# A change to a kernel

A Trainium2 kernel in raw Bass. Each change is traced through the code before it is run; then its result is given, and at the end why.

## The inputs

From the reference program:

~~~python
kernel_name = 'mk_conv_attn_hybrid_d4_conv_nchw96_76cf2a'
~~~

The reference program's inputs, by name, type and shape:

~~~text
x: float32 [64, 96, 28, 28]
L0_conv_r_w1: float32 [24, 96]
L0_conv_r_b1: float32 [24]
L0_conv_r_w2: float32 [4, 24]
L0_conv_r_b2: float32 [4]
L0_conv_exp_w: float32 [576, 96]
L0_conv_bn1_g: float32 [576]
L0_conv_bn1_b: float32 [576]
L0_conv_bn1_m: float32 [576]
L0_conv_bn1_v: float32 [576]
L0_conv_dw_w: float32 [4, 576, 5, 5]
L0_conv_bn2_g: float32 [576]
L0_conv_bn2_b: float32 [576]
L0_conv_bn2_m: float32 [576]
L0_conv_bn2_v: float32 [576]
L0_conv_se_w1: float32 [24, 576]
L0_conv_se_b1: float32 [24]
L0_conv_se_w2: float32 [576, 24]
L0_conv_se_b2: float32 [576]
L0_conv_pw_w: float32 [4, 96, 576]
L0_conv_bn3_g: float32 [96]
L0_conv_bn3_b: float32 [96]
L0_conv_bn3_m: float32 [96]
L0_conv_bn3_v: float32 [96]
L1_conv_w1: float32 [192, 96]
L1_conv_b1: float32 [192]
L1_conv_w2: float32 [96, 192]
L1_conv_b2: float32 [96]
L1_conv_ln_w: float32 [96]
L1_conv_ln_b: float32 [96]
L2_attn_w1: float32 [192, 96]
L2_attn_bn1_gamma: float32 [192]
L2_attn_bn1_beta: float32 [192]
L2_attn_bn1_mean: float32 [192]
L2_attn_bn1_var: float32 [192]
L2_attn_r: float32 [192, 192]
L2_attn_i: float32 [192, 192]
L2_attn_rb: float32 [192]
L2_attn_ib: float32 [192]
L2_attn_w2: float32 [96, 192]
L2_attn_bn2_gamma: float32 [96]
L2_attn_bn2_beta: float32 [96]
L2_attn_bn2_mean: float32 [96]
L2_attn_bn2_var: float32 [96]
L2_ffn_W1: float32 [384, 96]
L2_ffn_b1: float32 [384]
L2_ffn_W2: float32 [96, 384]
L2_ffn_b2: float32 [96]
L3_attn_Wqkv: float32 [96, 288]
L3_attn_bqkv: float32 [288]
L3_attn_Wff: float32 [96, 96]
L3_attn_bff: float32 [96]
L3_ffn_W1: float32 [384, 96]
L3_ffn_b1: float32 [384]
L3_ffn_W2: float32 [96, 384]
L3_ffn_b2: float32 [96]
~~~

## The kernel

This version passes the check below. Parts that the changes do not touch are left out, as marked.

~~~python
import concourse.bass as bass
from concourse import mybir
from contextlib import ExitStack
F32 = mybir.dt.float32
F16 = mybir.dt.float16
F8 = mybir.dt.float8e5
ALU = mybir.AluOpType
ACT = mybir.ActivationFunctionType
AX = mybir.AxisListType
IMAGES, C, H, W = 64, 96, 28, 28
T = H * W
HALF = T // 2
TROWS = 4
TT = TROWS * W
NT = T // TT
EXPERTS, HID, K5, PAD = 4, 6 * C, 5, 2
RED = C // 4
HP, WP = H + 2 * PAD, W + 2 * PAD
NG = 3
ND = (HID - 64 * NG) // 128
NS = ND + NG
PAIRS = H // 2
REACH = PAD + 1
NMAT = REACH * K5
RAD, TOPK = 3, 8
WIN = (TROWS + RAD + TROWS) * W
FH = 2 * C
NF = T // 2 + 1
FT = 99
NFT = -(-NF // FT)
KT = HALF // 4
QH = 4 * C
NQ = QH // 128
NEG, PICKED = -1.0e9, 4.0
NORM_SHIFT = 16
def window(t):
    first = max(0, TROWS * t - TROWS) * W
    last = min(H, TROWS * t + TROWS + RAD) * W
    return first, last - first
def build(nc, io, out):
    with ExitStack() as ctx:
        def sb(name, shape, dt=F32):
            return ctx.enter_context(nc.sbuf_tensor(name, shape, dt))
        PA = ctx.enter_context(nc.psum_tensor("PA", [128, 2, 512], F32))
        PB = ctx.enter_context(nc.psum_tensor("PB", [128, 2, 512], F32))
        PC = ctx.enter_context(nc.psum_tensor("PC", [128, 2, 512], F32))
        PD = ctx.enter_context(nc.psum_tensor("PD", [128, 2, 512], F32))
# ... lines 48 to 85 left out
        x1 = sb("x1", [C, T])
# ... lines 87 to 132 left out
        U = sb("U", [FT, 2 * NFT, C])
# ... lines 134 to 150 left out
        def halves(a):
            return a.rearrange("p (b t) -> p b t", b=2)
        def pair(p, rows=C):
            return p[0:rows, :, 0:HALF]
        s_load = ctx.enter_context(nc.semaphore("constants_loaded"))
        s_first = ctx.enter_context(nc.semaphore("first_image_loaded"))
        s_set = ctx.enter_context(nc.semaphore("dve_setup"))
        s_act = ctx.enter_context(nc.semaphore("act_setup"))
        s_pool = ctx.enter_context(nc.semaphore("pool_setup"))
        with nc.Block() as block:
            @block.sync
            def _(sp):
                sp.dma_start(xcur[:], io["x"][0]).then_inc(s_first, 16)
                for name in CONSTS:
                    to = cst[name] if name in SETUP_ONLY else cst[name][:]
                    sp.dma_start(to, io[name]).then_inc(s_load, 16)
                sp.wait_ge(s_first, 16)
            @block.gpsimd
            def _(gp):
                steps = 0
                for tile, value in ((h1[:], 0.0), (h1g[:], 0.0), (xl[:], 0.0), (xl[C:C + 1, :, 0:HALF], 1.0), (xl2[C:C + 1, :], 1.0)):
                    gp.memset(tile, value).then_inc(s_pool, 1)
                    steps += 1
                    gp.wait_ge(s_pool, steps)
                gp.wait_ge(s_load, 16 * len(CONSTS))
                for l in (0, 1):
                    for quantised, w in ((w1q[l], cst[f"q{l}_w1"]), (w2q[l], cst[f"q{l}_w2"])):
                        gp.tensor_copy(quantised[:], w, saturate=False).then_inc(s_pool, 1)
                        steps += 1
                        gp.wait_ge(s_pool, steps)
            norms = [("bn1", bn1, 1e-3), ("bn2", bn2, 1e-3), ("bn3", bn3, 1e-3), ("bnf", bnf, 1e-5), ("bnw", bnw, 1e-5)]
            @block.scalar
            def _(act):
                for n, (name, to, eps) in enumerate(norms):
                    act.wait_ge(s_set, 2 + n)
                    act.activation(to[:, 1, :], to[:, 0, :], ACT.Sqrt).then_inc(s_act, 1)
            @block.vector
            def _(dve):
                dve.memset(eps5[:], 1e-5)
                dve.memset(shiftb[:], 0.5 * NORM_SHIFT * 0.6931471805599453).then_inc(s_set, 1)
                count = 1
                dve.wait_ge(s_load, 16 * len(CONSTS))
                for name, to, eps in norms:
                    dve.tensor_scalar(to[:, 0, :], cst[name][:, 3, :], eps, None, ALU.add).then_inc(s_set, 1)
                    count += 1
                def step(ins):
                    nonlocal count
                    ins.then_inc(s_set, 1)
                    count += 1
                    dve.wait_ge(s_set, count)
                for n, (name, to, eps) in enumerate(norms):
                    src = cst[name]
                    r = src.shape[0]
                    dve.wait_ge(s_act, n + 1)
                    step(dve.reciprocal(to[:, 0, :], to[:, 1, :]))
                    step(dve.tensor_tensor(to[:, 0, :], to[:, 0, :], src[:, 0, :], ALU.mult))
                    f = fold_t[0:r, 0:src.shape[2]]
                    step(dve.tensor_tensor(f, src[:, 2, :], to[:, 0, :], ALU.mult))
                    step(dve.tensor_tensor(to[:, 1, :], src[:, 1, :], f, ALU.subtract))
                step(dve.tensor_tensor(wf1[:], cst["f_w1"], bnw[:, 0, :], ALU.mult))
                step(dve.tensor_copy(wf1[C:C + 1, :], bnw[C:C + 1, 1, :]))
                for l in (0, 1):
                    step(dve.tensor_copy(bq8[:, l, 0:NQ], cst[f"q{l}_b1"][:], saturate=False))
                    step(dve.tensor_copy(bq8[0:C, l, NQ:NQ + 1], cst[f"q{l}_b2"][:], saturate=False))
                    step(dve.tensor_copy(b1q[l][:], bq8[:, l, 0:NQ]))
                    step(dve.tensor_copy(b2q[l][:], bq8[0:C, l, NQ:NQ + 1]))
        names = SEMS
        sems = [ctx.enter_context(nc.semaphore(n)) for n in names]
        ready = dict(zip(names, sems))
        numbers = sorted(s.num for s in sems)
        clear = range(numbers[0], numbers[-1] + 1)
        assert len(clear) == len(sems)
        def rows_of(ap, parity):
            return ap.rearrange("p (y s x) -> p s y x", s=2, x=W)[:, parity]
        def one_pass(i, a, b, c, nxt=True, store=True):
            def expansion_bank(j):
                return (PA, PC)[j // 2 % 2][:, j % 2, 0:HALF]
            with nc.Block(no_gpsimd_drain=True) as block:
                @block.sync
                def _(sp):
                    if store:
                        sp.dma_start(out[bass.ds(i - 3, 1)].rearrange("o c t -> (o c) t"), xw[:]).then_inc(ready["stored"], 16)
                    if a and nxt:
                        sp.wait_ge(ready["x_shifted"], 1)
                        sp.dma_start(xcur[:], io["x"][bass.ds(i + 1, 1)].rearrange("o c t -> (o c) t"))\
                          .then_inc(ready["x_loaded"], 16)
                        sp.wait_ge(ready["x_loaded"], 16)
                    if store:
                        sp.wait_ge(ready["stored"], 16)
                @block.tensor
                def _(pe):
                    conv_done = [0]
                    def product(dst, lhsT, rhs, start=True, stop=True):
                        for hf in (0, 1):
                            m = pe.matmul(dst[0:lhsT.shape[1], hf, 0:HALF], lhsT, rhs[:, hf * HALF:(hf + 1) * HALF],
                                          start=start, stop=stop)
                        return m
                    def conv(count):
                        for k in range(conv_done[0], min(conv_done[0] + count, NG * NMAT) if a else 0):
                            g, m = divmod(k, NMAT)
                            if m == 0 and g >= 2:
                                pe.wait_ge(ready["matrices"], g - 1)
                                pe.wait_ge(ready["conv_kept"], g - 1)
                            blk, dx = divmod(m, K5)
                            ins = pe.matmul(PA[:, g % 2, 0:HALF], wmat[:, g % 2, m].rearrange("p s c -> p (s c)"),
                                            h1g[:, g, blk:blk + PAIRS, dx:dx + W], start=(m == 0), stop=(m == NMAT - 1))
                            if m == NMAT - 1:
                                ins.then_inc(ready["conv_pe"], 1)
                            conv_done[0] += 1
                    def route():
                        if not nxt:
                            return
                        if a:
                            pe.wait_ge(ready["conv_kept"], 2)
                        pe.wait_ge(ready["pooled"], 1)
                        pe.matmul(PA[0:RED, 1, 0:128], cst["r_w1"][:], pool[:, 0:1].to_broadcast([C, 128]),
                                  start=True, stop=True).then_inc(ready["router_h"], 1)
                        pe.wait_ge(ready["router_relu"], 1)
                        pe.matmul(PA[:, 1, 0:EXPERTS], hdn[:], cst["r_w2"][:], start=True, stop=True)\
                          .then_inc(ready["router_logits"], 1)
                    def expand(js):
                        for j in js if nxt else ():
                            if j == 0:
                                if a:
                                    pe.wait_ge(ready["x_loaded"], 16)
                                    pe.wait_ge(ready["conv_kept"], NG)
                                pe.wait_ge(ready["logits_read"], 1)
                            if j == 2 and b:
                                pe.wait_ge(ready["U"], 4)
                            if j >= 4:
                                pe.wait_ge(ready["expanded"], j - 3)
                            dst = expansion_bank(j)
                            if j < 2 * ND:
                                ins = pe.matmul(dst, cst["exp_w"][:, j // 2 * 128:j // 2 * 128 + 128],
                                                xcur[:, j % 2 * HALF:(j % 2 + 1) * HALF], start=True, stop=True)
                            else:
                                c0 = 128 * ND + 64 * (j - 2 * ND)
                                for r in (0, 1):
                                    ins = pe.matmul(dst[64 * r:64 * r + 64, :], cst["exp_w"][:, c0:c0 + 64],
                                                    rows_of(xcur[:], r), start=True, stop=True)
                            ins.then_inc(ready["expand"], 1)
                    def excite():
                        if not a:
                            return
                        if b:
                            pe.wait_ge(ready["attn_out"], 2)
                        pe.wait_ge(ready["dw_out"], NS)
                        for n in range(NS):
                            m = pe.matmul(PB[0:RED, 0, 0:1], cst["se_w1"][:, n, :], ssum[:, n:n + 1],
                                          start=(n == 0), stop=(n == NS - 1))
                        m.then_inc(ready["se_h"], 1)
                        pe.wait_ge(ready["se_z"], 1)
                        for n in range(NS):
                            m = pe.matmul(PB[0:128, 1, n:n + 1], cst["se_w2"][:, n * 128:(n + 1) * 128], z[:], start=True, stop=True)
                        m.then_inc(ready["se_logit"], 1)
                    def project(rows):
                        for r in rows if a else ():
                            pe.wait_ge(ready["wps"], 1)
                            for n in range(NS):
                                if n < ND:
                                    w, data = wps[:, n, :], rows_of(acc[:, n, :], r)
                                else:
                                    w, data = wps[64 * r:64 * r + 64, n, :], accg[64 * r:64 * r + 64, n - ND, :]
                                m = pe.matmul(PB[0:C, r, 0:HALF], w, data, start=(n == 0), stop=(n == NS - 1))
                            m.then_inc(ready["pw"], 1)
                    def centre(tag, src):
                        product(PD, cst["centre"][:], src).then_inc(ready[tag + "_centred"], 1)
                    def variance(tag):
                        pe.wait_ge(ready[tag + "_squared"], 2)
                        product(PD, cst["mean"][:], sq2[:]).then_inc(ready[tag + "_var"], 1)
                    def hidden(l, n):
                        if n == 0:
                            pe.wait_ge(ready[f"ffn{l}_normed"], 1)
                        else:
                            pe.wait_ge(ready[f"ffn{l}_h16"], n)
                        product(PD, w1q[l][:, n * 128:(n + 1) * 128], xq[:]).then_inc(ready[f"ffn{l}_h"], 1)
                    def contract(l):
                        pe.wait_ge(ready[f"ffn{l}_h16"], NQ)
                        for n in range(NQ):
                            pe.wait_ge(ready[f"ffn{l}_hq"], n + 1)
                            m = product(PD, w2q[l][:, n, :], hq[:, n, :], start=(n == 0), stop=(n == NQ - 1))
                        m.then_inc(ready[f"ffn{l}_y"], 1)
                    def keys_values(hf):
                        if hf == 0:
                            pe.wait_ge(ready["la_normed"], 1)
                        else:
                            pe.wait_ge(ready["kvT"], 1)
                        for j in range(4):
                            t0 = hf * HALF + j * KT
                            m = pe.matmul(PD[0:KT, j // 2, (j % 2) * FH:(j % 2 + 1) * FH], xl2[:, t0:t0 + KT],
                                          cst["w_kv"][:], start=True, stop=True)
                        m.then_inc(ready["kv"], 1)
                    def rest(k):
                        if not c:
                            return
                        if k == 0:
                            centre("ffn0", xh[:])
                        elif k == 1:
                            variance("ffn0")
                        elif k in (2, 3, 4):
                            hidden(0, k - 2)
                        elif k == 5:
                            contract(0)
                        elif k == 6:
                            pe.wait_ge(ready["ffn0_out"], 1)
                            centre("la", xw[:])
                        elif k == 7:
                            variance("la")
                        elif k in (8, 9):
                            keys_values(k - 8)
                        elif k == 10:
                            pe.wait_ge(ready["kvT"], 2)
                            for t in range(8):
                                m = pe.matmul(PD[0:C, 0, 0:C], kvT[:, t, C:2 * C], kvT[:, t, 0:C], start=(t == 0), stop=(t == 7))
                            m.then_inc(ready["kv_sum"], 1)
                        elif k == 11:
                            pe.wait_ge(ready["kv_masked"], 1)
                            pe.matmul(PD[0:C, 1, 0:C], kvm[:], cst["w_ff"][:], start=True, stop=True).then_inc(ready["kv_ff"], 1)
                        elif k == 12:
                            pe.wait_ge(ready["mff"], 1)
                            pe.matmul(PD[0:C + 1, 0, 0:C], cst["w_q"][:], mff[:], start=True, stop=True).then_inc(ready["q_kv_ff"], 1)
                        elif k == 13:
                            pe.wait_ge(ready["afull"], 1)
                            product(PD, afull[:], xl2[:]).then_inc(ready["lin"], 1)
                        elif k == 14:
                            pe.wait_ge(ready["lin_out"], 1)
                            centre("ffn1", xw[:])
                        elif k == 15:
                            variance("ffn1")
                        elif k in (16, 17, 18):
                            hidden(1, k - 16)
                        elif k == 19:
                            contract(1)
# ... lines 384 to 442 left out
                        def weigh(t):
                            k0, kn = window(t)
                            pe.wait_ge(ready["pT"], t + 1)
                            js = [j for j in range(3) if 0 <= t - 1 + j < NT]
                            for j in js:
                                n = min(TT, kn - ((t - 1 + j) * TT - k0))
                                m = pe.matmul(PB[0:C, t // 4, (t % 4) * TT:(t % 4 + 1) * TT], vT[0:n, t - 1 + j, :],
                                              pT[0:n, t, j, :], start=(j == js[0]), stop=(j == js[-1]))
                            m.then_inc(ready["agg"], 1)
# ... lines 452 to 469 left out
                    if b:
                        pe.wait_ge(ready["l1_out"], 1)
                        product(PB, cst["centre"][:], xa[:]).then_inc(ready["fn_centred"], 1)
                    rest(7)
                    if b:
                        pe.wait_ge(ready["fn_squared"], 1)
                        product(PC, cst["mean"][:], sq[:]).then_inc(ready["fn_var"], 1)
                    rest(8)
                    conv(2)
# ... lines 479 to 500 left out
                            if half_c == 0:
                                rest(11)
                    else:
                        rest(11)
                    rest(12)
                    conv(2)
                    rest(13)
                    conv(5)
                    route()
                    if b:
                        for part in (0, 1):
                            pe.wait_ge(ready["mixed"], 2 * part + 2)
                            for k in range(NFT):
                                fn = min(FT, NF - k * FT)
                                for half_c in (0, 1):
                                    m = pe.matmul(PC[0:fn, part, k * C:(k + 1) * C],
                                                  spec[:, 4 + part, half_c, k * FT:k * FT + fn], cst["f_w2"][:, half_c, :],
                                                  start=(half_c == 0), stop=(half_c == 1))
                            m.then_inc(ready["projected"], 1)
                    rest(14)
                    if b:
                        pe.wait_ge(ready["U"], 4)
                        for part in (1, 0):
                            for j in range(NFT):
                                fn = min(FT, NF - j * FT)
                                m = pe.matmul(PB[0:C, part, 0:NF], U[0:fn, part * NFT + j, :], cst["idft"][0:fn, part * NFT + j, :],
                                              start=(j == 0), stop=(j == NFT - 1))
                            m.then_inc(ready["inverse"], 1)
                    rest(15)
                    conv(NG * NMAT)
                    expand(range(0, 4))
                    rest(16)
                    excite()
                    rest(17)
                    project(range(0, 1))
                    rest(18)
                    project(range(1, 2))
                    expand(range(4, 6))
                    rest(19)
                    expand(range(6, 2 * ND + NG))
                @block.scalar
                def _(act):
                    A = act.activation
                    kept = [0]
                    LN_EXP = "natural_log_exp_and_others"
                    def keep_conv(count):
                        for g in range(kept[0], min(kept[0] + count, NG) if a else 0):
                            act.wait_ge(ready["conv_pe"], g + 1)
                            A(accg[:, g, :], PA[:, g % 2, 0:HALF], ACT.Identity, scale=bn2[:, 0, ND + g:ND + g + 1],
                              bias=bn2[:, 1, ND + g:ND + g + 1]).then_inc(ready["conv_kept"], 1)
                            kept[0] += 1
                    def silu_expanded(js):
                        for j in js if nxt else ():
                            act.wait_ge(ready["expand"], j + 1)
                            if a and j == 0:
                                act.wait_ge(ready["tap"], ND * K5 * K5)
                                act.wait_ge(ready["conv_pe"], NG)
                            n = j // 2 if j < 2 * ND else j - ND
                            if j < 2 * ND:
                                dst = h1[:, n, PAD + j % 2 * H // 2:PAD + (j % 2 + 1) * H // 2, PAD:PAD + W]
                            else:
                                dst = h1g[:, n - ND, PAD // 2:PAD // 2 + PAIRS, PAD:PAD + W]
                            A(dst, expansion_bank(j).rearrange("p (y x) -> p y x", x=W), ACT.Silu,
                              scale=bn1[:, 0, n:n + 1], bias=bn1[:, 1, n:n + 1]).then_inc(ready["expanded"], 1)
                    def silu_conv():
                        if a:
                            act.wait_ge(ready["conv_kept"], NG)
                            for g in range(NG):
                                A(accg[:, g, :], accg[:, g, :], ACT.Silu, accum_out=ssum[:, ND + g:ND + g + 1])\
                                    .then_inc(ready["dw_out"], 1)
                    def silu_taps():
                        if a:
                            for n in range(ND):
                                act.wait_ge(ready["tap"], ND * (K5 * K5 - 1) + n + 1)
                                A(acc[:, n, :], acc[:, n, :], ACT.Silu, scale=bn2[:, 0, n:n + 1],
                                  bias=bn2[:, 1, n:n + 1], accum_out=ssum[:, n:n + 1]).then_inc(ready["dw_out"], 1)
                    def gate(k):
                        if a and k == 0:
                            act.wait_ge(ready["se_h"], 1)
                            A(z[:], PB[0:RED, 0, 0:1], ACT.Silu, scale=1.0 / T, bias=cst["se_b1"][:]).then_inc(ready["se_z"], 1)
                        elif a:
                            act.wait_ge(ready["se_biased"], 1)
                            A(sg[:, 1, :], sg[:, 0, :], ACT.Tanh, scale=0.5).then_inc(ready["se_tanh"], 1)
                    def pool_next():
                        if nxt:
                            if a:
                                act.wait_ge(ready["x_loaded"], 16)
                            A(sq[:], xcur[:], ACT.Identity, accum_out=pool[:]).then_inc(ready["pooled"], 1)
                    def route(k):
                        if nxt and k == 0:
                            act.wait_ge(ready["router_h"], 1)
                            A(hdn[:], PA[0:RED, 1, 0:128], ACT.Relu, scale=1.0 / T, bias=cst["r_b1"][:])\
                                .then_inc(ready["router_relu"], 1)
                        elif nxt:
                            act.wait_ge(ready["logits"], 3)
                            A(rwe[:], lg[:], ACT.Exp, bias=lmx[:], accum_out=rws[:]).then_inc(ready["rw_exp"], 1)
                    def keep_and_square(tag):
                        act.wait_ge(ready[tag + "_centred"], 1)
                        A(halves(sq2[:]), pair(PD), ACT.Square).then_inc(ready[tag + "_squared"], 1)
                        A(halves(cen[:]), pair(PD), ACT.Identity).then_inc(ready[tag + "_squared"], 1)
                    def rstd(tag, to, src, eps=eps5):
                        act.wait_ge(ready[tag + "_var"], 1)
                        A(halves(to), src, ACT.Ln, bias=eps[0:C, :]).then_inc(ready[tag + "_rstd"], 1)
                        act.wait_ge(ready[tag + "_rstd"], 1)
                        A(to, to, ACT.Exp, scale=-0.5).then_inc(ready[tag + "_rstd"], 1)
                    def hidden(l, n):
                        act.wait_ge(ready[f"ffn{l}_h"], n + 1)
                        A(halves(h16[:, n, :]), pair(PD, 128), ACT.Identity).then_inc(ready[f"ffn{l}_h16"], 1)
                        if n:
                            quantise(l, n - 1)
                    def quantise(l, n):
                        act.wait_ge(ready[f"ffn{l}_g16"], n + 1)
                        A(hq[:, n, :], h16[:, n, :], ACT.Identity, saturate=False).then_inc(ready[f"ffn{l}_hq"], 1)
                    def rest(k):
                        if not c:
                            return
                        if k in (0, 6, 14):
                            keep_and_square({0: "ffn0", 6: "la", 14: "ffn1"}[k])
                        elif k in (1, 7, 15):
                            rstd({1: "ffn0", 7: "la", 15: "ffn1"}[k], rn2[:], pair(PD))
                        elif k in (2, 3, 4):
                            hidden(0, k - 2)
                        elif k in (16, 17, 18):
                            hidden(1, k - 16)
                        elif k in (5, 19):
                            l = k // 19
                            quantise(l, NQ - 1)
                            act.wait_ge(ready[f"ffn{l}_y"], 1)
                            A(halves(y16[:]), pair(PD), ACT.Identity).then_inc(ready[f"ffn{l}_y16"], 1)
                        elif k in (8, 9):
                            hf = k - 8
                            act.wait_ge(ready["kv"], hf + 1)
                            A(kvT[:, 4 * hf:4 * hf + 4, :].rearrange("p (b j) c -> p b (j c)", b=2), PD[0:KT, :, 0:2 * FH],
                              ACT.Identity).then_inc(ready["kvT"], 1)
                        elif k == 11:
                            act.wait_ge(ready["kv_ff"], 1)
                            A(mff[:], PD[0:C, 1, 0:C], ACT.Identity).then_inc(ready["mff"], 1)
                        elif k == 12:
                            act.wait_ge(ready["q_kv_ff"], 1)
                            A(afull[:], PD[0:C + 1, 0, 0:C], ACT.Identity).then_inc(ready["afull"], 1)
# ... lines 641 to 648 left out
                    if b:
# ... lines 650 to 655 left out
                        act.wait_ge(ready["ln_centred"], 1)
                        A(halves(ln_t[:]), pair(PB), ACT.Square).then_inc(ready["ln_squared"], 1)
                    if b:
                        act.wait_ge(ready["norm2_kept"], 1)
# ... lines 660 to 693 left out
                    if b:
                        act.wait_ge(ready["fn_centred"], 1)
                        A(halves(sq[:]), pair(PB), ACT.Square).then_inc(ready["fn_squared"], 1)
                    rest(7)
                    if b:
                        rstd("fn", rn[:], pair(PC))
                    rest(8)
                    if b:
                        act.wait_ge(ready["f_h"], 1)
                        A(hA[:].rearrange("p (b j) c -> p b (j c)", b=2), PC[0:FT, :, 0:2 * FH], ACT.Relu).then_inc(ready["hA"], 1)
                    pool_next()
                    rest(9)
                    if b:
                        for half_c, p in enumerate((PC, PB)):
# ... lines 708 to 711 left out
                            A(spec[:, 2, half_c, :], p[0:C, 0, 0:NF], ACT.Identity, scale=im, bias=ib)
                            A(spec[:, 3, half_c, :], p[0:C, 1, 0:NF], ACT.Identity, scale=rd).then_inc(ready["mix_i"], 1)
                            if half_c == 0:
                                rest(11)
                        rest(12)
                        for half_c in (0, 1):
                            for part in (0, 1):
                                act.wait_ge(ready["sums"], 2 * half_c + part + 1)
                                s = spec[:, 1 + 2 * part, half_c, :]
                                A(s, s, ACT.Relu).then_inc(ready["rectified"], 1)
                    else:
                        rest(11)
                        rest(12)
                    keep_conv(1)
                    route(0)
                    route(1)
                    if b:
                        for part in (0, 1):
                            act.wait_ge(ready["projected"], part + 1)
                            full = NFT - 1
                            A(U[:, part * NFT:part * NFT + full, :], PC[0:FT, part, 0:full * C].rearrange("p (k c) -> p k c", c=C),
                              ACT.Identity).then_inc(ready["U"], 1)
                            fn = NF - full * FT
                            A(U[0:fn, part * NFT + full, :], PC[0:fn, part, full * C:NFT * C], ACT.Identity).then_inc(ready["U"], 1)
                    rest(14)
                    rest(15)
                    if b:
                        act.wait_ge(ready["inverse"], 1)
                        A(odd, PB[0:C, 1, 0:NF], ACT.Identity, scale=bnf[:, 0, 0:1]).then_inc(ready["odd"], 1)
                    keep_conv(NG)
                    silu_conv()
                    rest(16)
                    silu_taps()
                    silu_expanded(range(0, 1))
                    gate(0)
                    silu_expanded(range(1, 3))
                    gate(1)
                    rest(17)
                    silu_expanded(range(3, 4))
                    rest(18)
                    silu_expanded(range(4, 6))
                    rest(19)
                    silu_expanded(range(6, 2 * ND + NG))
                @block.vector
                def _(dve):
                    tap_list = [(n, dy, dx) for dy in range(K5) for dx in range(K5) for n in range(ND)]
                    done = [0]
                    def taps(count):
                        if not a:
                            return
                        for n, dy, dx in tap_list[done[0]:done[0] + count]:
                            src = h1[:, n, dy:dy + H, dx:dx + W]
                            dst = acc[:, n, :].rearrange("p (y x) -> p y x", x=W)
                            k = kern[:, n, dy * K5 + dx:dy * K5 + dx + 1]
                            if dy + dx == 0:
                                m = dve.tensor_scalar(dst, src, k, None, ALU.mult)
                            else:
                                dve.wait_ge(ready["tap"], done[0] - ND + 1)
                                m = dve.scalar_tensor_tensor(dst, src, k, dst, ALU.mult, ALU.add)
                            m.then_inc(ready["tap"], 1)
                            done[0] += 1
                    def mix_projections():
                        if not a:
                            return
                        for e in range(EXPERTS):
# ... lines 777 to 781 left out
                            m.then_inc(ready["wpw"], 1)
                    def excite():
                        if not a:
                            return
                        dve.wait_ge(ready["se_logit"], 1)
                        dve.tensor_tensor(sg[:, 0, :], PB[:, 1, 0:NS], cst["se_b2"][:], ALU.add).then_inc(ready["se_biased"], 1)
                    def scale_projections():
                        if not a:
                            return
                        dve.wait_ge(ready["se_tanh"], 1)
                        dve.wait_ge(ready["wpw"], EXPERTS)
                        dve.scalar_tensor_tensor(wps[:], sg[:, 1, :].unsqueeze(2).to_broadcast([128, NS, C]), 1.0, wpw[:],
                                                 ALU.add, ALU.mult).then_inc(ready["wps"], 1)
                    def route(k):
                        if not nxt:
                            return
                        if k == 0:
                            dve.wait_ge(ready["router_logits"], 1)
                            dve.tensor_tensor(lg[:], PA[:, 1, 0:EXPERTS], cst["r_b2"][:], ALU.add).then_inc(ready["logits_read"], 1)
                            dve.wait_ge(ready["logits_read"], 1)
                            dve.tensor_reduce(rws[:], lg[:], AX.X, ALU.max).then_inc(ready["logits"], 1)
                            dve.wait_ge(ready["logits"], 1)
                            dve.tensor_scalar(lmx[:], rws[:], -1.0, None, ALU.mult).then_inc(ready["logits"], 2)
                        elif k == 1:
                            dve.wait_ge(ready["rw_exp"], 1)
                            dve.reciprocal(rwr[:], rws[:]).then_inc(ready["rw_step"], 1)
                            dve.wait_ge(ready["rw_step"], 1)
                            dve.tensor_scalar(rw[:, 0, :], rwe[:], rwr[:, 0:1], None, ALU.mult).then_inc(ready["rw_step"], 1)
                            dve.tensor_scalar(rw[:, 1, :], rwe[:], rwr[:, 0:1], 0.5, ALU.mult, ALU.mult).then_inc(ready["rw_step"], 1)
                            dve.wait_ge(ready["rw_step"], 3)
                            if a and NG > 2:
                                dve.wait_ge(ready["matrices"], NG - 2)
                            for e in range(EXPERTS):
                                w = rw[:, 0, e:e + 1]
                                if e == 0:
                                    n = dve.tensor_scalar(kerg[:], cst["dwg"][:, e], w, None, ALU.mult)
                                else:
                                    dve.wait_ge(ready["kerg"], e)
                                    n = dve.scalar_tensor_tensor(kerg[:], cst["dwg"][:, e], w, kerg[:], ALU.mult, ALU.add)
                                n.then_inc(ready["kerg"], 1)
                        else:
                            if a:
                                dve.wait_ge(ready["tap"], ND * K5 * K5)
                            for e in range(EXPERTS):
                                w = rw[:, 0, e:e + 1]
                                if e == 0:
                                    m = dve.tensor_scalar(kern[:], cst["dw"][:, e], w, None, ALU.mult)
                                else:
                                    dve.wait_ge(ready["kern"], e)
                                    m = dve.scalar_tensor_tensor(kern[:], cst["dw"][:, e], w, kern[:], ALU.mult, ALU.add)
                                m.then_inc(ready["kern"], 1)
                    def layer0_out(r):
                        if not a:
                            return
                        dve.wait_ge(ready["x_shifted"], 1)
                        if b:
                            dve.wait_ge(ready["enh_x"], 1)
                        dve.wait_ge(ready["pw"], r + 1)
                        dve.scalar_tensor_tensor(rows_of(x1[:], r), PB[0:C, r, 0:HALF].rearrange("p (y x) -> p y x", x=W),
                                                 bn3[:, 0, 0:1], rows_of(xsh[:], r), ALU.mult, ALU.add)\
                           .then_inc(ready["l0_out"], 1)
                    def rest(k):
                        if not c:
                            return
                        if k in (2, 3, 4, 16, 17, 18):
                            l, n = (0, k - 2) if k < 16 else (1, k - 16)
                            dve.wait_ge(ready[f"ffn{l}_h16"], n + 1)
                            dve.tensor_scalar(h16[:, n, :], h16[:, n, :], b1q[l][:, n:n + 1], 0.0, ALU.add, ALU.max)\
                               .then_inc(ready[f"ffn{l}_g16"], 1)
                        elif k in (5, 19):
                            l = k // 19
                            dve.wait_ge(ready[f"ffn{l}_y16"], 1)
                            dve.tensor_scalar(y16[:], y16[:], b2q[l][:, 0:1], None, ALU.add).then_inc(ready[f"ffn{l}_yb"], 1)
                            if l == 1:
                                dve.wait_ge(ready["ffn1_yb"], 1)
                                dve.tensor_tensor(xw[:], xw[:], y16[:], ALU.add).then_inc(ready["ffn1_out"], 1)
                        elif k == 10:
                            dve.wait_ge(ready["kv_sum"], 1)
                            dve.tensor_tensor(kvm[:], PD[0:C, 0, 0:C], cst["heads"][:], ALU.mult).then_inc(ready["kv_masked"], 1)
                        elif k == 13:
                            dve.wait_ge(ready["lin"], 1)
                            dve.scalar_tensor_tensor(halves(xw[:]), pair(PD), cst["b_ff"][:, 0:1], halves(xw[:]), ALU.add, ALU.add)\
                               .then_inc(ready["lin_out"], 1)
                    if b:
# ... lines 866 to 874 left out
                        dve.wait_ge(ready["gn_group"], 1)
                        dve.tensor_copy(gm[:], PB[0:C, 0, 0:2]).then_inc(ready["gn_step"], 1)
                        dve.wait_ge(ready["gn_step"], 3)
                        dve.scalar_tensor_tensor(gs[:, 0:1], gm[:, 0:1], gm[:, 0:1], gm[:, 1:2], ALU.mult, ALU.subtract)\
# ... lines 879 to 882 left out
                        dve.wait_ge(ready["gn_step"], 4)
                        dve.tensor_scalar(v[:], x1[:], gs[:, 2:3], gs[:, 3:4], ALU.mult, ALU.add).then_inc(ready["gn_out"], 1)
                    taps(9)
                    if b:
                        dve.wait_ge(ready["norm2"], 1)
                        dve.tensor_scalar(halves(rn[:]), pair(PC), 1e-24, None, ALU.max).then_inc(ready["norm2_kept"], 1)
                    taps(2)
                    if b:
# ... lines 891 to 895 left out
                        dve.wait_ge(ready["ln_rstd"], 2)
                        dve.tensor_tensor(normed, pair(PB), halves(sq[:]), ALU.mult).then_inc(ready["ln_out"], 1)
                    rest(2)
                    if b:
# ... lines 900 to 949 left out
                    if b:
                        dve.wait_ge(ready["fn_centred"], 1)
                        dve.wait_ge(ready["fn_rstd"], 2)
                        dve.tensor_tensor(normed[:, 0], PB[0:C, 0, 0:HALF], rn[:, 0:HALF], ALU.mult).then_inc(ready["fn_normed"], 1)
                        dve.tensor_tensor(normed[:, 1], PB[0:C, 1, HALF - 1::-1], rn[:, T - 1:HALF - 1:-1], ALU.mult)\
                           .then_inc(ready["fn_normed"], 1)
# ... lines 956 to 967 left out
                    for half_c in (0, 1):
                        if b:
                            dve.wait_ge(ready["mix_r"], half_c + 1)
                            P, Q, S, R, D, E = (spec[:, k, half_c, :] for k in range(6))
                            dve.tensor_tensor(D, P, Q, ALU.subtract)
                            dve.tensor_tensor(Q, P, Q, ALU.add).then_inc(ready["sums"], 1)
                            dve.wait_ge(ready["mix_i"], half_c + 1)
                            dve.tensor_tensor(E, S, R, ALU.add)
                            dve.tensor_tensor(R, S, R, ALU.subtract).then_inc(ready["sums"], 1)
                        taps(4 if half_c == 0 else 2)
                    if b:
                        for part in (0, 1):
                            for half_c in (0, 1):
                                dve.wait_ge(ready["sums"], 4)
                                dve.wait_ge(ready["rectified"], 2 * half_c + part + 1)
                                s = spec[:, 4 + part, half_c, :]
                                dve.scalar_tensor_tensor(s, s, 0.0, spec[:, 1 + 2 * part, half_c, :], ALU.max,
                                                         ALU.subtract if part else ALU.add).then_inc(ready["mixed"], 1)
                    rest(13)
                    taps(2)
                    route(0)
                    taps(2)
                    route(1)
                    taps(3)
                    if b:
                        dve.wait_ge(ready["shifted"], 1)
                        dve.wait_ge(ready["odd"], 1)
                        mirror = slice(T - 1, T // 2, -1)
                        dve.tensor_tensor(fwd, enh[:, 0:NF], odd, ALU.add).then_inc(ready["sides"], 1)
                        dve.tensor_tensor(bwd, enh[:, mirror], odd[:, 1:NF - 1], ALU.subtract).then_inc(ready["sides"], 1)
                        dve.wait_ge(ready["inverse"], 2)
                        if c:
                            dve.wait_ge(ready["ffn0_out"], 1)
                            dve.wait_ge(ready["ffn0_centred"], 1)
                        dve.wait_ge(ready["sides"], 1)
                        dve.scalar_tensor_tensor(xh[:, 0:NF], PB[0:C, 0, 0:NF], bnf[:, 0, 0:1], fwd, ALU.mult, ALU.add)\
                           .then_inc(ready["attn_out"], 1)
                        dve.wait_ge(ready["sides"], 2)
                        dve.scalar_tensor_tensor(xh[:, mirror], PB[0:C, 0, 1:NF - 1], bnf[:, 0, 0:1], bwd,
                                                 ALU.mult, ALU.add).then_inc(ready["attn_out"], 1)
                    taps(len(tap_list) - done[0])
                    rest(16)
                    route(2)
                    excite()
                    scale_projections()
                    rest(17)
                    rest(18)
                    layer0_out(0)
                    layer0_out(1)
                    rest(19)
                @block.gpsimd
                def _(gp):
                    def matrices(slots, of_next=False):
                        for g in slots if (nxt if of_next else a) else ():
                            if of_next:
                                gp.wait_ge(ready["kerg"], EXPERTS)
                                if a:
                                    gp.wait_ge(ready["conv_pe"], NG)
                            else:
                                gp.wait_ge(ready["conv_pe"], g - 1)
                            gp.tensor_tensor(wmat[:, g % 2].rearrange("p m s c -> p (m s) c"),
                                             cst["diag"][:].unsqueeze(1).to_broadcast([128, 2 * NMAT, 64]),
                                             kerg[:, g, :].unsqueeze(2).to_broadcast([128, 2 * NMAT, 64]), ALU.mult)\
                              .then_inc(ready["matrices"], 1)
                    def norm(tag, to, **how):
                        gp.wait_ge(ready[tag + "_squared"], 2)
                        gp.wait_ge(ready[tag + "_rstd"], 2)
                        gp.tensor_tensor(to, cen[:], rn2[:], ALU.mult, **how).then_inc(ready[tag + "_normed"], 1)
                    if a:
                        gp.tensor_scalar(xsh[:], xcur[:], 1.0, bn3[:, 1, 0:1], ALU.mult, ALU.add).then_inc(ready["x_shifted"], 1)
                    if c:
                        norm("ffn0", xq[:], saturate=False)
                    matrices(range(2, NG))
                    if b:
                        gp.wait_ge(ready["ln_out"], 1)
                        gp.wait_ge(ready["ln_var"], 1)
                        gp.tensor_scalar(halves(ln_t[:]), normed, cst["l1_ln"][:, 0:1], cst["l1_ln"][:, 1:2], ALU.mult, ALU.add)\
                          .then_inc(ready["ln_affine"], 1)
                        gp.wait_ge(ready["enh"], 2)
                        gp.tensor_tensor(ex, enh[:], x1[:], ALU.add).then_inc(ready["enh_x"], 1)
                    if c:
                        gp.wait_ge(ready["ffn0_yb"], 1)
                        if store:
                            gp.wait_ge(ready["stored"], 16)
                        gp.tensor_tensor(xw[:], xh[:], y16[:], ALU.add).then_inc(ready["ffn0_out"], 1)
                    if b:
                        gp.wait_ge(ready["l1_out"], 1)
                        gp.tensor_scalar(enh[:], xa[:], 1.0, bnf[:, 1, 0:1], ALU.mult, ALU.add).then_inc(ready["shifted"], 1)
                    if c:
                        norm("la", xl2[0:C, :])
                        norm("ffn1", xq[:], saturate=False)
                    matrices(range(2), of_next=True)
# ... lines 1060 to 1070 left out
SEMS = """x_loaded stored
# ... lines 1072 to 1081 left out
SETUP_ONLY = ("bnw", "f_w1", "q0_w1", "q0_w2", "q1_w1", "q1_w2")
CONSTS = {
# ... lines 1084 to 1127 left out
def kernel(**inputs):
# ... lines 1129 to 1134 left out
    def slots(a):
        return a[slot.T]
    def row_pairs(a):
        out = np.zeros(a.shape[:3] + (REACH, K5, 2), a.dtype)
        a = a.reshape(a.shape[:3] + (K5, K5))
        for r in (0, 1):
            for pair in range(REACH):
                for s in (0, 1):
                    dy = 2 * pair + r - s
                    if 0 <= dy < K5:
                        out[64 * r:64 * r + 64, :, :, pair, :, s] = a[64 * r:64 * r + 64, :, :, dy]
        return out.reshape(out.shape[:3] + (2 * NMAT,))
# ... lines 1147 to 1152 left out
    data = {
        "x": g["x"].reshape(IMAGES, C, T),
        "r_w1": L0("r_w1").T, "r_b1": L0("r_b1")[:, None], "r_w2": L0("r_w2").T,
        "r_b2": np.broadcast_to(L0("r_b2")[None], (128, EXPERTS)),
        "exp_w": L0("exp_w").T, "bn1": bn(1), "bn2": bn(2),
        "bn3": np.stack([L0(f"bn3_{s}") for s in "gbmv"], 1)[:, :, None],
# ... lines 1159 to 1181 left out
    for name, a in data.items():
        assert name == "x" or list(a.shape) == CONSTS[name], name
        arrays[f"in_{name}"] = np.ascontiguousarray(a)
        io[name] = nc.dram_tensor(f"in_{name}", a.shape, F32, kind="ExternalInput").ap()
    out = nc.dram_tensor("out_dram", (IMAGES, C, T), F32, kind="ExternalOutput").ap()
# ... lines 1187 to 1190 left out
~~~

## The check

Each version is built for the chip and then run in the instruction-level simulator with its race detector on. The run must end, and the outputs must be finite and agree with the reference within bounds. A version can fail by a data race, a semaphore race, a deadlock, NaN or inf, wrong values, a read of memory that it has not written, or a refusal by the build. The simulator fills memory that was never written with NaN and refuses most reads of bytes that still belong to an earlier tile.

## Change 1, to the kernel above

~~~diff
--- before.py
+++ after.py
@@ -224,7 +224,7 @@
             return ap.rearrange("p (y s x) -> p s y x", s=2, x=W)[:, parity]
         def one_pass(i, a, b, c, nxt=True, store=True):
             def expansion_bank(j):
-                return (PA, PC)[j // 2 % 2][:, j % 2, 0:HALF]
+                return PA[:, j % 2, 0:HALF]
             with nc.Block(no_gpsimd_drain=True) as block:
                 @block.sync
                 def _(sp):
@@ -275,10 +275,8 @@
                                     pe.wait_ge(ready["x_loaded"], 16)
                                     pe.wait_ge(ready["conv_kept"], NG)
                                 pe.wait_ge(ready["logits_read"], 1)
-                            if j == 2 and b:
-                                pe.wait_ge(ready["U"], 4)
-                            if j >= 4:
-                                pe.wait_ge(ready["expanded"], j - 3)
+                            if j >= 2:
+                                pe.wait_ge(ready["expanded"], j - 1)
                             dst = expansion_bank(j)
                             if j < 2 * ND:
                                 ins = pe.matmul(dst, cst["exp_w"][:, j // 2 * 128:j // 2 * 128 + 128],
@@ -293,7 +291,7 @@
                         if not a:
                             return
                         if b:
-                            pe.wait_ge(ready["attn_out"], 2)
+                            pe.wait_ge(ready["mix_i"], 2)
                         pe.wait_ge(ready["dw_out"], NS)
                         for n in range(NS):
                             m = pe.matmul(PB[0:RED, 0, 0:1], cst["se_w1"][:, n, :], ssum[:, n:n + 1],
@@ -311,7 +309,7 @@
                                     w, data = wps[:, n, :], rows_of(acc[:, n, :], r)
                                 else:
                                     w, data = wps[64 * r:64 * r + 64, n, :], accg[64 * r:64 * r + 64, n - ND, :]
-                                m = pe.matmul(PB[0:C, r, 0:HALF], w, data, start=(n == 0), stop=(n == NS - 1))
+                                m = pe.matmul(PC[0:C, r, 0:HALF], w, data, start=(n == 0), stop=(n == NS - 1))
                             m.then_inc(ready["pw"], 1)
                     def centre(tag, src):
                         product(PD, cst["centre"][:], src).then_inc(ready[tag + "_centred"], 1)
@@ -507,6 +505,12 @@
                     rest(13)
                     conv(5)
                     route()
+                    rest(14)
+                    conv(3)
+                    rest(15)
+                    conv(NG * NMAT)
+                    expand(range(0, 2))
+                    rest(16)
                     if b:
                         for part in (0, 1):
                             pe.wait_ge(ready["mixed"], 2 * part + 2)
@@ -517,23 +521,21 @@
                                                   spec[:, 4 + part, half_c, k * FT:k * FT + fn], cst["f_w2"][:, half_c, :],
                                                   start=(half_c == 0), stop=(half_c == 1))
                             m.then_inc(ready["projected"], 1)
-                    rest(14)
+                    excite()
                     if b:
                         pe.wait_ge(ready["U"], 4)
+                        if a:
+                            pe.wait_ge(ready["se_biased"], 1)
                         for part in (1, 0):
                             for j in range(NFT):
                                 fn = min(FT, NF - j * FT)
                                 m = pe.matmul(PB[0:C, part, 0:NF], U[0:fn, part * NFT + j, :], cst["idft"][0:fn, part * NFT + j, :],
                                               start=(j == 0), stop=(j == NFT - 1))
                             m.then_inc(ready["inverse"], 1)
-                    rest(15)
-                    conv(NG * NMAT)
-                    expand(range(0, 4))
-                    rest(16)
-                    excite()
                     rest(17)
                     project(range(0, 1))
                     rest(18)
+                    expand(range(2, 4))
                     project(range(1, 2))
                     expand(range(4, 6))
                     rest(19)
@@ -724,7 +726,14 @@
                         rest(12)
                     keep_conv(1)
                     route(0)
+                    rest(14)
                     route(1)
+                    rest(15)
+                    keep_conv(NG)
+                    silu_conv()
+                    rest(16)
+                    silu_taps()
+                    gate(0)
                     if b:
                         for part in (0, 1):
                             act.wait_ge(ready["projected"], part + 1)
@@ -733,21 +742,14 @@
                               ACT.Identity).then_inc(ready["U"], 1)
                             fn = NF - full * FT
                             A(U[0:fn, part * NFT + full, :], PC[0:fn, part, full * C:NFT * C], ACT.Identity).then_inc(ready["U"], 1)
-                    rest(14)
-                    rest(15)
+                    silu_expanded(range(0, 1))
+                    gate(1)
+                    silu_expanded(range(1, 2))
                     if b:
                         act.wait_ge(ready["inverse"], 1)
                         A(odd, PB[0:C, 1, 0:NF], ACT.Identity, scale=bnf[:, 0, 0:1]).then_inc(ready["odd"], 1)
-                    keep_conv(NG)
-                    silu_conv()
-                    rest(16)
-                    silu_taps()
-                    silu_expanded(range(0, 1))
-                    gate(0)
-                    silu_expanded(range(1, 3))
-                    gate(1)
                     rest(17)
-                    silu_expanded(range(3, 4))
+                    silu_expanded(range(2, 4))
                     rest(18)
                     silu_expanded(range(4, 6))
                     rest(19)
@@ -837,7 +839,7 @@
                         if b:
                             dve.wait_ge(ready["enh_x"], 1)
                         dve.wait_ge(ready["pw"], r + 1)
-                        dve.scalar_tensor_tensor(rows_of(x1[:], r), PB[0:C, r, 0:HALF].rearrange("p (y x) -> p y x", x=W),
+                        dve.scalar_tensor_tensor(rows_of(x1[:], r), PC[0:C, r, 0:HALF].rearrange("p (y x) -> p y x", x=W),
                                                  bn3[:, 0, 0:1], rows_of(xsh[:], r), ALU.mult, ALU.add)\
                            .then_inc(ready["l0_out"], 1)
                     def rest(k):
@@ -975,6 +977,12 @@
                             dve.tensor_tensor(E, S, R, ALU.add)
                             dve.tensor_tensor(R, S, R, ALU.subtract).then_inc(ready["sums"], 1)
                         taps(4 if half_c == 0 else 2)
+                    rest(13)
+                    taps(2)
+                    route(0)
+                    taps(2)
+                    route(1)
+                    taps(2)
                     if b:
                         for part in (0, 1):
                             for half_c in (0, 1):
@@ -983,12 +991,12 @@
                                 s = spec[:, 4 + part, half_c, :]
                                 dve.scalar_tensor_tensor(s, s, 0.0, spec[:, 1 + 2 * part, half_c, :], ALU.max,
                                                          ALU.subtract if part else ALU.add).then_inc(ready["mixed"], 1)
-                    rest(13)
-                    taps(2)
-                    route(0)
-                    taps(2)
-                    route(1)
-                    taps(3)
+                    taps(len(tap_list) - done[0])
+                    rest(16)
+                    route(2)
+                    excite()
+                    scale_projections()
+                    rest(17)
                     if b:
                         dve.wait_ge(ready["shifted"], 1)
                         dve.wait_ge(ready["odd"], 1)
@@ -1005,12 +1013,6 @@
                         dve.wait_ge(ready["sides"], 2)
                         dve.scalar_tensor_tensor(xh[:, mirror], PB[0:C, 0, 1:NF - 1], bnf[:, 0, 0:1], bwd,
                                                  ALU.mult, ALU.add).then_inc(ready["attn_out"], 1)
-                    taps(len(tap_list) - done[0])
-                    rest(16)
-                    route(2)
-                    excite()
-                    scale_projections()
-                    rest(17)
                     rest(18)
                     layer0_out(0)
                     layer0_out(1)
~~~

### Trace

1. The diff, hunk by hunk.
 - `expansion_bank`: PA/PC alternation becomes PA bank j % 2 only.
 - `expand`: the `U` wait at j == 2 goes; `expanded >= j - 1` from j = 2 replaces `j - 3` from j = 4.
 - `excite`: wait `attn_out` 2 becomes `mix_i` 2; it still writes PB.
 - `project`: output moves from PB to PC; `layer0_out` reads PC.
 - PE order: rest(14), conv(3), rest(15), all conv, expand(0,2) and rest(16) come before the `projected` matmuls; then excite, inverse (new wait `se_biased` 1 if a), rest(17), project(0), rest(18), expand(2,4), project(1).
 - ACT order: route(0), rest(14), route(1), rest(15), keep_conv, silu_conv, rest(16), silu_taps, gate(0), U, silu 0, gate(1), silu 1, odd, rest(17), silu 2-3.
 - DVE order: rest(13) and routing before `mixed`; taps, rest(16), route(2), excite, scale_projections and rest(17) before `attn_out`.

2. Numbers. HALF = 392, ND = 3, NG = 3, NS = 6, so expand runs j = 0..8; NMAT = 20, conv has 60 matmuls, taps 75; NF = 393, NFT = 4. A 392-column fp32 output takes 1568 bytes of a 2048-byte bank. Two banks of PA hold j parity 0 and 1.

3. Does expand overwrite an unread PA bank? j = 0 waits `conv_kept` 3 if a, so ACT has read all conv outputs, and `logits_read` 1, so DVE has read the router logits in PA bank 1; ACT's read of the router hidden is ordered by `router_relu`. j = 2 (bank 0) waits `expanded` 1, the read of j = 0. j = 3 waits 2, the read of j = 1. j = 8 waits 7, the read of j = 6. ACT reads j in order 0, 1, 2-3, 4-5, 6-8, each with one increment, so the count names the right j.

4. The dropped `U` wait protected PC from expand at j = 2. Expand no longer touches PC. The new PC writer is project, with reads by DVE. ACT's last PC reads are the four `U` activations; PE executes `pe.wait_ge(ready["U"], 4)` before inverse, and project(0) stands later in the same queue. When b is false, no printed PE or ACT work other than project touches PC in that pass. The two rows use banks 0 and 1: DVE reading bank 0 while PE fills bank 1 is a different-bank pair, which the Trainium skill's PSUM page allows. `pw >= r + 1` orders each read.

5. Is `mix_i` 2 enough for excite to write PB? PB's readers before this are ACT's mix activations at half_c = 1, and the increment sits on the last one, the read of bank 1. The read of bank 0 just before carries none. The Trainium skill's PSUM page states that the ScalarE queue is strict FIFO and that an increment on an engine instruction fires on its completion. Does anything stronger stand in front? Yes: PE has already waited `mixed` 4, reached only after DVE saw `rectified` 4. Those are still later ACT instructions, and `dw_out` 6 is later again, with many activations between. Nothing else printed reads PB between the mix and the inverse.

6. Excite against inverse in PB. The `se_h` matmuls write bank 0; ACT gate(0) reads it and raises `se_z`, which PE awaits. The `se_logit` matmuls write bank 1; DVE `excite` reads `PB[:, 1, 0:NS]` and raises `se_biased`; PE waits 1 before part 1 of inverse writes bank 1. Part 0 writes bank 0, free since `se_z`. ACT's `odd` reads bank 1 after `inverse` 1 while PE writes bank 0. DVE reads bank 0 after `inverse` 2. No later writer of PB remains in the pass, since project left it. Every first matmul has start=True, so the bits left by excite are cleared.

7. A cycle up to `projected`? PE's route needs `router_relu` from ACT route(0), which stands first. DVE route(0) needs `router_logits`. ACT rest(14) needs `ffn1_centred`: PE rest(14) waits `lin_out` from DVE rest(13), now after the `sums` loop. ACT reaches that point after `rectified`, whose own wait is only on `sums`. ACT route(1) needs `logits` 3 from DVE route(0); DVE route(1) then needs `rw_exp`. PE issues rest(15) and all 60 conv matmuls without needing `rw_exp`. ACT keep_conv then gives `conv_kept` 3, which expand j = 0 awaits. PE rest(16) needs `ffn1_normed`, from Pool, whose inputs are `ffn1_squared` 2 and `ffn1_rstd` 2. `mixed` needs only `rectified` and `sums`. All advance.

8. From there on, ACT rest(16) gets `ffn1_h` 1 and silu_taps waits for 75 taps. DVE runs `mixed`, then the remaining taps, with no wait on ACT beyond `rectified`. PE excite then has `dw_out` 6. ACT gate(0) stands before the U copies, and PE's excite stands after `projected`: PE can finish `projected` without U, so gate(0) sees `se_h`, then ACT does U. DVE excite needs `se_logit`, which needs only `se_z`. Inverse needs U 4 and `se_biased` 1; both are available. DVE scale_projections needs `se_tanh`, after silu of j = 0, whose matmul was issued earlier. This part has no circle.

9. The tail. DVE rest(17) sits before `attn_out` and waits `ffn1_h16` 2. ACT rest(17) follows `odd`, which needs `inverse` 1, not `attn_out`. PE hidden(1,1) needs `ffn1_h16` 1. ACT quantise(1,0) needs `ffn1_g16` 1 from DVE rest(16), already passed. PE project(0) needs `wps`, before DVE rest(17). PE rest(18) needs h16 2; expand(2,4) needs `expanded` 1 and 2, done before `odd`. expand(4,6) needs 3 and 4 from ACT silu(2,4), which precedes ACT rest(18). PE contract needs g16 3 from DVE rest(18), after `attn_out`; that depends on `odd`, `inverse` 2, `ffn0_centred` and Pool. j = 6 needs `expanded` 5, before ACT rest(19). It closes.

10. SBUF hazards of the moves. silu of j = 0 overwrites h1 after `tap` 75; `h1g` writes (j ≥ 6) follow `conv_pe` 3. route(2) rewrites kern after `tap` 75. `xh` writes still wait `ffn0_out` and `ffn0_centred`. sq2 and cen are rewritten in rest(14) after `lin_out`, which lies behind `la_normed`. taps slices end at 75 whatever the split, because the last call takes `len(tap_list) - done[0]`.

11. The aliases of `odd`, `fwd`, `bwd` and `ex` are on lines left out. They are written later than before, after `inverse`; whether one shares bytes with h16 or sg cannot be seen here.

12. Other flags. With a false, excite and project vanish, and the `se_biased` wait is guarded by `if a`; U 4 still covers PB and PC. With nxt false, expand, route and silu_expanded vanish together. With c false, both sides of every rest vanish. With b false, PB is touched first by excite with no earlier reader printed.

13. Semaphores. The new waits on `mix_i` (two increments from ACT, in order), `se_biased` (one) and `expanded` (one per j, all ACT) each have one incrementing queue, and each semaphore stays on one engine's increments.

14. Weighing. No fault was found on printed lines; arithmetic is unchanged in value. The riskiest new access is excite's PB write after only `mix_i` 2, closed by ACT's FIFO order and by the `mixed` and `dw_out` waits ahead of it; next is project into PC, closed by the `U` 4 wait. The unseen aliases leave some doubt. The forecast is a pass.

Verdict before the run: it passes the check (chance of passing: 86 in 100).

### Result

The version passed the check.

## Why change 1 passed

A near version deadlocked:

~~~text
DeadlockException: Deadlock detected!
simulate(): machine quiescent with 31 timeline(s) still parked — deadlock:
  core 0 I-401: parked on SemWait { wait: SyncWait { sync_type: semaphore, id: 109, ant_name: Some("router_relu"), wait_mode: sem_ge_imm, wait_value: Some(1), wait_reg: None }, receive_overhead_ns: 29 }
  core 0 I-464: parked on SemWait { wait: SyncWait { sync_type: semaphore, id: 118, ant_name: Some("conv_pe"), wait_mode: sem_ge_imm, wait_value: Some(3), wait_reg: None }, receive_overhead_ns: 8 }
[cut]
~~~

From that version to this one:

~~~diff
--- before.py
+++ after.py
@@ -725,9 +725,10 @@
                         rest(11)
                         rest(12)
-                    keep_conv(NG)
+                    keep_conv(1)
                     route(0)
                     rest(14)
                     route(1)
                     rest(15)
+                    keep_conv(NG)
                     silu_conv()
                     rest(16)
~~~

The easiest place to break is the router hand-off between PE and ACT, and `keep_conv(1)` standing before `route(0)` on ACT keeps it right. PE's `route()` waits `pe.wait_ge(ready["conv_kept"], 2)`, issues the router matmul and waits `router_relu` 1. With `b` false, only afterwards, in `conv(3)` (the earlier counts are partly on left-out lines), does PE issue the last matmul of the third group, whose increment makes `conv_pe` 3.

In such a pass ACT must therefore free the second group and run `route(0)` before it waits for the third. `keep_conv(1)` adds one group to those kept earlier, on left-out lines; `keep_conv(NG)` after `rest(15)` takes the third.

The near version had `keep_conv(NG)` in front of `route(0)`. Its message shows the two ends of the cycle: I-401 parked on `router_relu` 1 (likely PE in `route()`) and I-464 parked on `conv_pe` 3 (likely ACT in `keep_conv(NG)`). PE had got past `conv_kept` 2, so two groups were kept and only the third blocked. The deciding rule comes from the code and the message: each queue stops at an unmet wait, and each increment stood behind the other's wait.

The bank moves hold by `pe.wait_ge(ready["U"], 4)` for PC and `se_biased` for PB bank 1.

On a chip. No chip run of this version is shown, and a pass in the simulator leaves that open.

The trace in hindsight. The forecast was right. Steps 7 to 9, walking the queues for a cycle, decided it, but step 7 passed over the protecting line: "ACT route(0), which stands first" is false, since `keep_conv(1)` precedes it and PE's `route()` first needs `conv_kept` 2.

Step 7 also says "`mixed` needs only `rectified` and `sums`"; on DVE it now stands behind `route(1)`, which waits `rw_exp`.

Step 2's "NMAT = 20, conv has 60 matmuls" is wrong: REACH is 3, so NMAT is 15 and the matmuls 45; step 7 repeats "all 60".

Step 5's "Nothing else printed reads PB between the mix and the inverse" is false: `gate(0)` and DVE `excite` do, as step 6 says.

Step 11's "They are written later than before, after `inverse`" is false for `ex`: Pool writes it, with the `enh_x` increment, on a line that the diff does not move and that does not wait for `inverse`.

The result settles step 11's alias doubt for this check.

To carry over. When a change reorders one engine's queue around a two-way hand-off, check that no wait placed before the reply needs an increment that the other engine issues only after receiving that reply; count how many groups each `keep_conv` call takes.
